# A change to a kernel

A Trainium2 kernel in raw Bass for eight cores. Each change is traced through the code before it is run; then its result is given, and at the end why.

## The inputs

From the reference program:

~~~python
kernel_name = 'mk_seq_postln_d1_jaxref_1024_683f3a'
def setup_inputs(seed: int = 0):
    np.random.seed(seed)
    _w = jnp.asarray
    def _L0_attn_setup():
        import jax, jax.numpy as jnp
        import numpy as np
        DIM = 1024
        NUM_HEADS = 16
        NUM_KV_HEADS = 2
        HEAD_DIM = DIM // NUM_HEADS
        REPEATS = NUM_HEADS // NUM_KV_HEADS
        WINDOW = 256
        HALF = WINDOW // 2
        BATCH, SEQ = (2, 2048)
        key = jax.random.key(seed)
        ks = jax.random.split(key, 9)
        sc = 1.0 / np.sqrt(DIM)
        return {'x': jax.random.normal(ks[0], (BATCH, SEQ, DIM), jnp.float32), 'Wq': jax.random.normal(ks[1], (DIM, NUM_HEADS * HEAD_DIM), jnp.float32) * sc, 'bq': jax.random.normal(ks[2], (NUM_HEADS * HEAD_DIM,), jnp.float32) * 0.01, 'Wk': jax.random.normal(ks[3], (DIM, NUM_KV_HEADS * HEAD_DIM), jnp.float32) * sc, 'bk': jax.random.normal(ks[4], (NUM_KV_HEADS * HEAD_DIM,), jnp.float32) * 0.01, 'Wv': jax.random.normal(ks[5], (DIM, NUM_KV_HEADS * HEAD_DIM), jnp.float32) * sc, 'bv': jax.random.normal(ks[6], (NUM_KV_HEADS * HEAD_DIM,), jnp.float32) * 0.01, 'Wo': jax.random.normal(ks[7], (DIM, DIM), jnp.float32) * sc, 'bo': jax.random.normal(ks[8], (DIM,), jnp.float32) * 0.01}
    _L0_attn_in = _L0_attn_setup()
    def _L0_ffn_setup():
        import jax, jax.numpy as jnp
        import numpy as np
        DIM = 1024
        def _reference_tuple_inner(x, W_r, W_k, W_v, mu_r, mu_k):
            B, T, C = x.shape
            x_prev = jnp.concatenate([jnp.zeros((B, 1, C), x.dtype), x[:, :-1, :]], axis=1)
            xr = mu_r * x + (1.0 - mu_r) * x_prev
            xk = mu_k * x + (1.0 - mu_k) * x_prev
            r = jax.nn.sigmoid(jnp.einsum('btc,dc->btd', xr, W_r))
            k = jnp.einsum('btc,dc->btd', xk, W_k)
            k_act = jnp.square(jax.nn.relu(k))
            out = r * jnp.einsum('btc,dc->btd', k_act, W_v)
            new_state = x[:, -1, :]
            return (out, new_state)
        key = jax.random.key(seed)
        ks = jax.random.split(key, 6)
        B, T, C = (8, 2048, DIM)
        x = jax.random.normal(ks[0], (B, T, C), dtype=jnp.float32)
        s = 1.0 / np.sqrt(C)
        W_r = jax.random.uniform(ks[1], (C, C), jnp.float32, -s, s)
        W_k = jax.random.uniform(ks[2], (C, C), jnp.float32, -s, s)
        W_v = jax.random.uniform(ks[3], (C, C), jnp.float32, -s, s)
        mu_r = jax.random.uniform(ks[4], (C,), jnp.float32)
        mu_k = jax.random.uniform(ks[5], (C,), jnp.float32)
        return {'x': x, 'W_r': W_r, 'W_k': W_k, 'W_v': W_v, 'mu_r': mu_r, 'mu_k': mu_k}
    _L0_ffn_in = _L0_ffn_setup()
    _d = {
        "L0_attn_x": _L0_attn_in["x"],
        "L0_attn_Wq": _L0_attn_in["Wq"],
        "L0_attn_bq": _L0_attn_in["bq"],
        "L0_attn_Wk": _L0_attn_in["Wk"],
        "L0_attn_bk": _L0_attn_in["bk"],
        "L0_attn_Wv": _L0_attn_in["Wv"],
        "L0_attn_bv": _L0_attn_in["bv"],
        "L0_attn_Wo": _L0_attn_in["Wo"],
        "L0_attn_bo": _L0_attn_in["bo"],
        "L0_ffn_W_r": _L0_ffn_in["W_r"],
        "L0_ffn_W_k": _L0_ffn_in["W_k"],
        "L0_ffn_W_v": _L0_ffn_in["W_v"],
        "L0_ffn_mu_r": _L0_ffn_in["mu_r"],
        "L0_ffn_mu_k": _L0_ffn_in["mu_k"],
    }
    _x0 = _d["L0_attn_x"]
    _d["L0_attn_x"] = jax.random.normal(jax.random.fold_in(jax.random.key(seed), 1), (4, 4096, 1024), dtype=_x0.dtype)
    del _x0
    return _d
~~~

## The kernel

This version passes the check below. Parts that the changes do not touch are left out, as marked.

~~~python
import numpy as np
import concourse.bass as bass
import concourse.mybir as mybir
from concourse.bass_utils import run_bass_kernel_spmd
from contextlib import ExitStack
F32 = mybir.dt.float32
BF16 = mybir.dt.bfloat16
AF = mybir.ActivationFunctionType
ALU = mybir.AluOpType
D = 1024
KC = 8
B_ = 4
S = 4096
T = 2048
NT = 16
NR = NT + 1
# ... lines 17 to 22 stand in the diff
HSTEP = 16
NSTEP = 8 * NT + 1
HROW = 2
NH = 4
F0 = 58
BIG = 1.0e30
def pos(t, i):
    n = 8 * t + i
    return n + (n >= HSTEP)
def step(n):
    if n == HSTEP:
        return None
    return divmod(n - (n > HSTEP), 8)
def row_tile(a):
    return a if a < HROW else a - 1
def q_group(t):
    return 0 if t < 2 else 1 + (t - 2) // 4
def key_group(t):
# ... lines 41 to 50 stand in the diff
AV_AT = {}
for _n, _t, _h in AV:
    AV_AT.setdefault(_n, []).append((_t, _h))
def row_last_av(a):
    return AV_INDEX[(None, 0)] if a == HROW else AV_INDEX[(row_tile(a), 1)]
def row_first_av(a):
    return AV_INDEX[(None, 0)] if a == HROW else AV_INDEX[(row_tile(a), 0)]
def plan_units():
    units, slots = [], {}
    def put(n, u):
        slots.setdefault(n, []).append(len(units))
        units.append(u)
    fixed = {}
    for a in range(NR):
        for b in range(2):
            fixed[o_slot(a) + b] = ("o", a, b)
    early = [("q", 0, dc) for dc in range(2, 8)] + [("K", 1, 0), ("V", 0, 0), ("V", 1, 0)]
# ... lines 68 to 75 left out
    put(-1, ("K", 0, 0))
# ... lines 77 to 79 left out
    while early or ffn:
        if n in fixed:
            put(n, fixed[n])
        elif n < F0:
# ... lines 84 to 89 left out
            put(n, ffn.pop(0))
        n += 1
    assert not early
    return units, slots, n
UNITS, SLOT, NUNIT = plan_units()
# ... lines 95 to 101 stand in the diff
    DVE_COUNT.append((DVE_COUNT[-1] if DVE_COUNT else 0) + (_u[0] not in BY_ACT))
def slot_of(u):
    return UNIT_SLOT[INDEX[u]]
def mix_slot(h):
    return (52, 83, 115, 143)[h]
def mix_plan():
    at = {}
    for h in range(NH):
        ops = [("d", h, 0), ("d", h, 1)] + [("xk", h, c) for c in range(8)] + [("xr", h, c) for c in range(8)]
        rate = 2
        for k, op in enumerate(ops):
            at.setdefault(mix_slot(h) + k // rate, []).append(op)
        at.setdefault(mix_slot(h) + 18 // rate, []).append(("prev", h, 0))
    return at
MIX = mix_plan()
def y_slot(a):
    n = o_slot(a) + 5
    t = row_tile(a)
    if a > HROW and t % 4 == 0 and t:
# ... lines 121 to 124 left out
def build_nc():
    nc = bass.Bass("TRN2", target_bir_lowering=False)
    st = ExitStack()
    def dram(name, shape, kind="ExternalInput"):
        return nc.dram_tensor(name, shape, F32, kind=kind)
    def sb(name, shape, dt=BF16):
        return st.enter_context(nc.sbuf_tensor(name, shape, dt))
    def sem(name):
        return st.enter_context(nc.semaphore(name))
    xt_in = [dram("xt%d" % g, [4, 128, 2 * XW[g]]) for g in range(5)]
    xres = dram("xres", [NR * 128, D])
    wq_in = dram("wq", [8, 128, D])
    wk_in = dram("wk", [128, D])
    wv_in = dram("wv", [128, D])
    wo_in = dram("wo", [KC, 128, D])
    wr_in = dram("wr", [KC, 128, D])
    wkf_in = dram("wkf", [KC, 128, D])
# ... lines 142 to 149 stand in the diff
    early = sb("early", [128, 4104])
    w16o = sb("w16o", [128, KC, D])
    w16r = sb("w16r", [128, KC, D])
    w16kf = sb("w16kf", [128, KC, D])
# ... lines 154 to 160 stand in the diff
    qh = sb("qh", [128, 64])
    ph = sb("ph", [128, 384])
    pth = sb("pth", [128, 3, 128])
    ao = sb("ao", [128, 2, 8, 128])
    zx = sb("zx", [128, 2, D], F32)
    yT = sb("yT", [128, KC, 528])
    krelu = sb("krelu", [128, 2, 512])
    zb = sb("zb", [128, 2, D], F32)
# ... lines 169 to 177 stand in the diff
    shal = sb("shal", [128, 2], F32)
    st1 = sb("st1", [128, 2, 12], F32)
    st2 = sb("st2", [128, 2, 12], F32)
    mhalf = sb("mhalf", [128, 1], F32)
    psc = st.enter_context(nc.psum_tensor("psc", [128, 4, 512], F32))
    po = st.enter_context(nc.psum_tensor("po", [128, 2, 512], F32))
    pm = st.enter_context(nc.psum_tensor("pm", [128, 2, 512], F32))
    def xt(g, kc, lo, hi):
        return bufx[:, g % 2, kc * XW[g] + lo:kc * XW[g] + hi]
    w16k = early[:, 0:1024].rearrange("p (a b) -> p a b", b=128)
    w16v = early[:, 1024:2048].rearrange("p (a b) -> p a b", b=128)
    q0 = early[:, 2048:2048 + 8 * 257].rearrange("p (a b) -> p a b", b=257)
    dif = early[:, 0:4096].rearrange("p (a b) -> p a b", b=512)
    xk = bufx[:, 1, :].rearrange("p (a b) -> p a b", b=512)
# ... lines 192 to 198 stand in the diff
    d_wk, d_wv, d_wo = sem("d_wk"), sem("d_wv"), sem("d_wo")
    d_wr, d_wkf, d_wvf = sem("d_wr"), sem("d_wkf"), sem("d_wvf")
    d_wq = [sem("d_wq%d" % j) for j in range(8)]
    d_x0 = [sem("d_x0%d" % j) for j in range(4)]
    d_xt = [None] + [sem("d_xt%d" % g) for g in range(1, 5)]
# ... lines 204 to 224 stand in the diff
                e.wait_ge(s_ex, n - 1)
            if n == HSTEP:
                e.wait_ge(s_qh, 1)
                for g in range(2):
                    mm = e.matmul(psc[64 * g:64 * g + 64, 2 * (n % 2), 0:KB], qh[64 * g:64 * g + 64, :],
                                  k16[64 * g:64 * g + 64, 0:KB], start=True, stop=False,
                                  tile_position=(64 * g, 64 * g), skip_group_check=True)
                for g in range(2):
                    mm = masked(n, 0, g, g, 1)
                mm.then_inc(s_qk, 1)
                return
            t, i = step(n)
            if i == 0:
                e.wait_ge(s_ea, ACT_COUNT[INDEX[("K", key_group(t), 0)]])
            if t in (0, 2, 6, 10, 14):
                e.wait_ge(s_ea, ACT_COUNT[INDEX[("q", q_group(t), i)]])
            for x in range(2):
                for g in range(2):
                    s = g ^ x
                    lo = 128 * t + 64 * x
                    if t < 2:
                        q = q0[64 * g:64 * g + 64, i, 1 + lo:65 + lo]
                    else:
                        q = qy[64 * g:64 * g + 64, t, i, 64 * x:64 * x + 64]
                    mm = e.matmul(psc[64 * s:64 * s + 64, 2 * (n % 2) + x, 0:KB], q,
                                  k16[64 * g:64 * g + 64, 64 + lo:64 + lo + KB],
                                  start=True, stop=False, tile_position=(64 * g, 64 * s),
                                  skip_group_check=True)
            for x in range(2):
                for g in range(2):
                    mm = masked(n, x, g, g ^ x, 0)
            mm.then_inc(s_qk, 1)
        def unit(u):
            kind, a, b = UNITS[u]
            bank = u % 2
            if u >= 2:
                if UNITS[u - 2][0] in BY_ACT:
# ... lines 262 to 278 stand in the diff
                for kc in range(KC):
                    mm = e.matmul(pm[:, bank, 0:QHI[a] - QLO[a]],
                                  bufq[:, b, 128 * kc:128 * kc + 128],
                                  xt(a, kc, QLO[a], QHI[a]),
                                  start=(kc == 0), stop=(kc == KC - 1))
            elif kind == "o":
# ... lines 285 to 288 left out
                for kc in range(KC):
                    mm = e.matmul(pm[:, bank, :], ao[:, a % 2, kc, :], w16o[:, kc, 512 * b:512 * b + 512],
                                  start=(kc == 0), stop=(kc == KC - 1))
            elif kind == "k":
                if a == 0 and b == 0:
                    e.wait_ge(d_wkf, 128)
                for kc in range(KC):
                    if b == 0:
                        e.wait_ge(s_mix, 16 * a + kc + 1)
                    mm = e.matmul(pm[:, bank, :], w16kf[:, kc, 128 * b:128 * b + 128], xk[:, kc, :],
                                  start=(kc == 0), stop=(kc == KC - 1))
            elif kind == "r":
# ... lines 301 to 305 left out
                for kc in range(KC):
                    mm = e.matmul(pm[:, bank, :], xr[:, kc, 128 * t:128 * t + 128],
                                  w16r[:, kc, 512 * b:512 * b + 512],
                                  start=(kc == 0), stop=(kc == KC - 1))
            else:
# ... lines 311 to 313 left out
                if a == 0 and b == 0:
                    e.wait_ge(d_wvf, 128)
                for kc in range(KC):
                    mm = e.matmul(pm[:, bank, :], kact[:, kc, 128 * t:128 * t + 128],
# ... lines 318 to 330 stand in the diff
                    for g in range(2):
                        s = g ^ x
                        e.matmul(po[64 * g:64 * g + 64, x, 0:256],
                                 v16[:, t + 1 + x + k, 64 * g:64 * g + 64],
                                 pt[:, pairs, 3 * x + k, 64 * s:64 * s + 64],
                                 start=(k == 0), stop=False,
                                 tile_position=(0, 64 * g), skip_group_check=True)
            for x in range(2):
                for g in range(2):
                    s = g ^ x
                    mm = e.matmul(po[64 * g:64 * g + 64, x, 0:256],
                                  v16[64 * x:64 * x + 64, t + 3 - 2 * x, 64 * g:64 * g + 64],
                                  pt[64 * x:64 * x + 64, pairs, 2, 64 * s:64 * s + 64],
                                  start=False, stop=True,
                                  tile_position=(64 * x, 64 * g), skip_group_check=True)
# ... lines 346 to 352 stand in the diff
                             pth[:, 1 + k, 64 * g:64 * g + 64:8],
                             start=(k == 0), stop=False,
                             tile_position=(0, 64 * g), skip_group_check=True)
            for g in range(2):
                mm = e.matmul(po[64 * g:64 * g + 64, 0, 0:8], v16[64:128, 0, 64 * g:64 * g + 64],
                              pth[64:128, 0, 64 * g:64 * g + 64:8],
                              start=False, stop=True,
                              tile_position=(64, 64 * g), skip_group_check=True)
            mm.then_inc(s_av, 1)
        for u in SLOT[-1]:
            unit(u)
        e.wait_ge(d_mask, 16)
        e.wait_ge(d_ident, 16)
        scores(0)
        for n in range(NSLOT):
            if n + 1 < NSTEP:
# ... lines 369 to 374 stand in the diff
                else:
                    values(t, half)
    def scalar(e):
        e.add_instruction(mybir.InstLoadActFuncSet(
            name=nc.get_next_instruction_name(), act_func_set_id=0, ins=[], outs=[]))
        def exps(n):
            if n == HSTEP:
                e.wait_ge(s_mx, n + 1)
                e.activation(ph[:, 64:384], psc[:, 2 * (n % 2), 0:KB], AF.Exp,
                             bias=nmax[:, n % 4, 0:1],
# ... lines 385 to 392 stand in the diff
                                 bias=nmax[:, n % 4, x:x + 1],
                                 accum_out=sall[:, t % 2, 2 * i + x:2 * i + x + 1])
            a.then_inc(s_ex, 1)
        def evac(u):
            kind, a, b = UNITS[u]
            if kind not in BY_ACT:
# ... lines 399 to 422 stand in the diff
                        e.wait_ge(d_cols, 16)
                    e.activation(q0[:, b, :], src[:, 0:257], AF.Identity,
                                 bias=bq_s[:, b:b + 1]).then_inc(s_ea, 1)
                else:
                    w = QHI[a]
                    t0 = 2 + 4 * (a - 1)
                    e.activation(qy[:, t0:t0 + w // 128, b, :],
                                 src[:, 0:w].rearrange("p (t c) -> p t c", c=128),
                                 AF.Identity, bias=bq_s[:, b:b + 1]).then_inc(s_ea, 1)
            elif kind == "k":
                e.activation(krelu[:, b % 2, :], src, AF.Relu).then_inc(s_ea, 1)
            else:
                if a == 0 and b == 0:
                    e.wait_ge(s_mm, INDEX[("q", 4, 7)] + 1)
                if a >= 2 and b == 0:
                    e.wait_ge(s_ed, DVE_COUNT[INDEX[("v", a - 2, 1)]])
                e.activation(th[a % 2][:, 512 * b:512 * b + 512], src, AF.Tanh,
                             scale=0.5).then_inc(s_ea, 1)
        def square(h, dc):
            e.wait_ge(s_ea, ACT_COUNT[INDEX[("k", h, dc)]])
            if h >= 1 and dc == 0:
                e.wait_ge(s_mm, INDEX[("v", 4 * h - 1, 1)] + 1)
            if h == 0 and dc == 0:
                e.wait_ge(s_mm, INDEX[("q", 4, 7)] + 1)
            e.activation(kact[:, dc, :], krelu[:, dc % 2, :], AF.Square).then_inc(s_ka, 1)
        def ao_out(t, half):
            k = AV_INDEX[(t, half)]
            e.wait_ge(s_av, k + 1)
# ... lines 451 to 458 stand in the diff
                             AF.Copy).then_inc(s_ao, 1)
                return
            e.activation(ao[:, a % 2, 4 * half:4 * half + 4, :].rearrange("p i (x q) -> p x i q", q=64),
# ... lines 462 to 469 stand in the diff
            for t, half in AV_AT.get(n - 1, ()):
                ao_out(t, half)
            if n < NSTEP:
                exps(n)
            for u in SLOT.get(n - 1, ()):
                if UNITS[u][0] == "k":
                    square(UNITS[u][1], UNITS[u][2])
            for a in range(NR):
                if n == o_slot(a) + 2:
                    e.wait_ge(s_ed, DVE_COUNT[INDEX[("o", a, 1)]])
                    e.activation(y_place(a), zx[:, a % 2, :], AF.Square,
                                 accum_out=st1[:, a % 2, 2:3]).then_inc(s_sq1, 1)
                if n == o_slot(a) + 4:
                    e.wait_ge(s_ln1, a + 1)
                    e.activation(y_place(a), zx[:, a % 2, :], AF.Identity, scale=st1[:, a % 2, 8:9],
                                 bias=st1[:, a % 2, 9:10]).then_inc(s_y, 1)
            for r in range(NT):
                if n == slot_of(("v", r, 1)) + 1:
                    e.wait_ge(s_z2, r + 1)
                    e.activation(junk[:, :], zb[:, r % 2, :], AF.Square,
                                 accum_out=st2[:, r % 2, 2:3]).then_inc(s_sq2, 1)
                if n == slot_of(("v", r, 1)) + 3:
                    e.wait_ge(s_ln2, r + 1)
                    e.activation(zb[:, r % 2, :], zb[:, r % 2, :], AF.Identity,
                                 scale=st2[:, r % 2, 8:9],
                                 bias=st2[:, r % 2, 9:10]).then_inc(s_o, 1)
            for u in SLOT.get(n, ()):
# ... lines 497 to 509 stand in the diff
            e.tensor_reduce(nmax[:, n % 4, 0:b], psc[:, 2 * (n % 2):2 * (n % 2) + b, 0:KB],
                            mybir.AxisListType.X, ALU.max, negate=True).then_inc(s_mx, 1)
        def recip(t, j):
            e.wait_ge(s_ex, pos(t, 2 * j + 1) + 1)
            e.reciprocal(rall[:, t % 2, 4 * j:4 * j + 4], sall[:, t % 2, 4 * j:4 * j + 4]).then_inc(s_rc, 1)
        def norm(t, j, i):
            if i % 2 == 0:
                e.wait_ge(s_rc, 4 * t + j + 1)
            for x in range(2):
                p = p16[:, i, KB * x:KB * x + KB]
                op = e.tensor_scalar(p, p, rall[:, t % 2, 2 * i + x:2 * i + x + 1], None, ALU.mult)
            if i % 2 == 1:
                op.then_inc(s_nm, 1)
        def norm_halo():
            e.wait_ge(s_ex, HSTEP + 1)
            e.reciprocal(shal[:, 1:2], shal[:, 0:1]).then_inc(s_rch, 1)
            e.wait_ge(s_rch, 1)
            e.tensor_scalar(ph[:, 64:384], ph[:, 64:384], shal[:, 1:2], None, ALU.mult).then_inc(s_nmh, 1)
        def evac(u):
            kind, a, b = UNITS[u]
            if kind in BY_ACT:
# ... lines 531 to 540 stand in the diff
                e.wait_ge(s_ea, ACT_COUNT[INDEX[("r", a, b)]])
                if a >= 2 and b == 0:
                    e.wait_ge(d_out[a % 2], 16 * (a // 2))
                e.scalar_tensor_tensor(zb[:, a % 2, 512 * b:512 * b + 512],
                                       th[a % 2][:, 512 * b:512 * b + 512], 1.0, src,
                                       ALU.add, ALU.mult).then_inc(s_ed, 1)
                if b == 1:
                    e.wait_ge(s_ed, DVE_COUNT[u])
                    e.scalar_tensor_tensor(zb[:, a % 2, :], zb[:, a % 2, :], 0.5,
                                           qy[:, a, :, :].rearrange("p a b -> p (a b)"),
                                           ALU.mult, ALU.add,
                                           accum_out=st2[:, a % 2, 0:1]).then_inc(s_z2, 1)
        def mix(op, h, c):
            if op == "d":
                if c == 0:
                    for t in range(4):
                        e.wait_ge(d_yT[t], 16 * (h + 1))
                    if h == 0:
                        e.wait_ge(d_yh, 16)
                        e.wait_ge(s_mm, INDEX[("V", 4, 0)] + 1)
                        e.wait_ge(s_qk, pos(2, 0))
                e.tensor_tensor(dif[:, 4 * c:4 * c + 4, :], yT[:, 4 * c:4 * c + 4, 16:528],
                                yT[:, 4 * c:4 * c + 4, 15:527], ALU.subtract).then_inc(s_d, 1)
            elif op == "prev":
                e.wait_ge(s_mix, 16 * h + 16)
                e.tensor_copy(yT[:, :, 15:16], yT[:, :, 527:528]).then_inc(s_pc, 1)
            else:
                if op == "xk" and c in (0, 4):
                    e.wait_ge(s_d, 2 * h + 1 + c // 4)
                if c == 0:
                    last = [("q", 3, 7), ("k", h - 1, 7)] if op == "xk" else [("q", 4, 7), ("r", 4 * h - 1, 1)]
                    e.wait_ge(s_mm, INDEX[last[h >= 1]] + 1)
# ... lines 573 to 582 stand in the diff
                        recip(t, j)
                        norm(t, j, 2 * j)
                    if n == pos(t, 2 * j + 1) + 2:
                        norm(t, j, 2 * j + 1)
            if n == HSTEP - 4:
                e.wait_ge(s_ea, ACT_COUNT[INDEX[("q", 0, 7)]])
                e.tensor_copy(qh[:, :].rearrange("p (i r) -> p i r", r=8),
                              q0[:, :, 0:1].broadcast_to([128, 8, 8])).then_inc(s_qh, 1)
            if n == HSTEP + 1:
                norm_halo()
            for op in MIX.get(n, ()):
                mix(*op)
            for u in SLOT.get(n, ()):
                evac(u)
    def gpsimd(e):
        def x_piece(g, j):
            w = 2 * XW[g]
            e.dma_start(bufx[:, g % 2, w * j:w * j + w], xt_in[g].ap()[j]) \
                .then_inc(d_x0[j] if g == 0 else d_xt[g], 16)
        def wq_piece(j):
            e.dma_start(bufq[:, j, :], wq_in.ap()[j]).then_inc(d_wq[j], 16)
        e.dma_start(early[:, 0:1024], wk_in.ap()).then_inc(d_wk, 16)
# ... lines 605 to 607 left out
        e.dma_start(mask[:, :, :, :], mask_in.ap()).then_inc(d_mask, 16)
        e.dma_start(ident[:, :], ident_in.ap()).then_inc(d_ident, 16)
        for j in range(1, 4):
            wq_piece(j)
        e.dma_start(early[:, 1024:2048], wv_in.ap()).then_inc(d_wv, 16)
# ... lines 613 to 616 left out
        e.dma_start(bo_s[:, :], bo_in.ap()).then_inc(d_bo, 16)
        n_p = 0
        def small(ins):
            nonlocal n_p
            n_p += 1
            ins.then_inc(s_p, 1)
            e.wait_ge(s_p, n_p)
        def mean(stat, two):
            total = stat[:, 0:1]
            if two:
                small(e.tensor_tensor(stat[:, 3:4], stat[:, 0:1], stat[:, 1:2], ALU.add))
                total = stat[:, 3:4]
            small(e.tensor_scalar(stat[:, 4:5], total, -1.0 / D, 0.0, ALU.mult, ALU.add))
            small(e.tensor_tensor(stat[:, 5:6], stat[:, 4:5], stat[:, 4:5], ALU.mult))
        def rstd(stat, masked, done):
            small(e.tensor_scalar(stat[:, 6:7], stat[:, 2:3], 1.0 / D, 1e-5, ALU.mult, ALU.add))
            small(e.tensor_tensor(stat[:, 7:8], stat[:, 6:7], stat[:, 5:6], ALU.subtract))
            if masked:
                small(e.tensor_tensor(stat[:, 10:11], stat[:, 7:8], mhalf[:, :], ALU.pow))
                small(e.tensor_tensor(stat[:, 8:9], stat[:, 10:11], m_lo, ALU.mult))
# ... lines 637 to 652 stand in the diff
                if n == 8:
                    e.wait_ge(s_mm, INDEX[("V", 0, 0)] + 1)
# ... lines 655 to 662 stand in the diff
                x_piece(3, n - 19)
            if 23 <= n < 31:
                e.dma_start(w16kf[:, n - 23, :], wkf_in.ap()[n - 23]).then_inc(d_wkf, 16)
            if 34 <= n < 38:
                if n == 34:
                    e.wait_ge(s_mm, INDEX[("q", 2, 7)] + 1)
# ... lines 669 to 672 left out
                e.dma_start(w16vf[:, n - 47, :], wvf_in.ap()[n - 47]).then_inc(d_wvf, 16)
            for a in range(NR):
                if n == o_slot(a) + 2:
                    e.wait_ge(s_ed, DVE_COUNT[INDEX[("o", a, 1)]])
# ... lines 677 to 684 stand in the diff
                    mean(st2[:, r % 2, :], False)
                    e.wait_ge(s_sq2, r + 1)
# ... lines 687 to 698 stand in the diff
                e.wait_ge(s_av, AV_INDEX[(t - 1, j // 2)] + 1)
            e.dma_start(pt[:, 2 * j:2 * j + 2, :, :].rearrange("p a c q -> p (a c) q"),
                        p16[:, 2 * j:2 * j + 2, :].rearrange("p a b -> p (a b)"),
                        transpose=True).then_inc(d_pt[j], 16)
# ... lines 703 to 710 stand in the diff
                e.wait_ge(s_pc, h)
# ... lines 712 to 728 stand in the diff
            for r in range(NT):
                if n == slot_of(("v", r, 1)) + 4:
                    e.wait_ge(s_o, r + 1)
                    e.dma_start(out.ap()[128 * r:128 * r + 128, :], zb[:, r % 2, :]) \
                        .then_inc(d_out[r % 2], 16)
        e.wait_ge(d_out[0], 16 * NT // 2)
        e.wait_ge(d_out[1], 16 * NT // 2)
    with nc.Block() as block:
        @block.sync
        def _(e):
            sync(e)
        @block.gpsimd
        def _(e):
            gpsimd(e)
        @block.tensor
        def _(e):
            tensor(e)
        @block.scalar
        def _(e):
            scalar(e)
        @block.vector
        def _(e):
# ... lines 751 to 765 left out
def _host_inputs(L0_attn_x, L0_attn_Wq, L0_attn_bq, L0_attn_Wk, L0_attn_bk,
                 L0_attn_Wv, L0_attn_bv, L0_attn_Wo, L0_attn_bo,
                 L0_ffn_W_r, L0_ffn_W_k, L0_ffn_W_v, L0_ffn_mu_r, L0_ffn_mu_k):
    x = np.ascontiguousarray(np.asarray(L0_attn_x, dtype=np.float32))
    heads = np.array([h for i in range(8) for h in (i, 8 + i)])
    order = (heads[:, None] * 64 + np.arange(64)[None, :]).reshape(-1)
    wq = _rows_first(np.asarray(L0_attn_Wq, np.float32)[:, order])
    w = np.arange(KB)[None, :]
    masks = []
    for r in (np.arange(128)[:, None] % 64, np.full((128, 1), 63)):
        m = np.where((w >= r) & (w <= r + 255), 0.0, -BIG).reshape(128, 5, 64)
        masks.append(m[:, 0:5:4, :])
    shared = dict(
        wq=np.ascontiguousarray(wq.reshape(128, KC, 8, 128).transpose(2, 0, 1, 3)).reshape(8, 128, D),
        wk=_rows_first(np.asarray(L0_attn_Wk, np.float32)).reshape(128, D),
        wv=_rows_first(np.asarray(L0_attn_Wv, np.float32)).reshape(128, D),
        wo=_by_chunks(np.asarray(L0_attn_Wo, np.float32)[order, :]),
        wr=_by_chunks(np.asarray(L0_ffn_W_r, np.float32).T),
# ... lines 784 to 791 stand in the diff
    for core in range(8):
        b, h = divmod(core, 2)
        t0 = h * T
        lo = t0 - 192
        xp = np.zeros((XC, D), dtype=np.float32)
        s_lo, s_hi = max(lo, 0), min(lo + XC, S)
        xp[s_lo - lo:s_hi - lo, :] = x[b, s_lo:s_hi, :]
        xT = np.ascontiguousarray(xp.T).reshape(KC, 128, XC).transpose(1, 0, 2)
# ... lines 800 to 806 stand in the diff
        cols[:, 20:28] = np.asarray(L0_ffn_mu_k, np.float32).reshape(8, 128).T
        m = dict(shared)
        for g in range(5):
            xg = xT[:, :, XO[g]:XO[g] + XW[g]].reshape(128, 4, 2 * XW[g])
            m["xt%d" % g] = np.ascontiguousarray(xg.transpose(1, 0, 2))
        rows = [xp[192 + 128 * t:320 + 128 * t, :] for t in range(NT)]
        rows.insert(HROW, np.broadcast_to(xp[191:192, :], (128, D)))
        m["xres"] = np.ascontiguousarray(np.concatenate(rows, 0))
        m["cols"] = cols
        in_maps.append(m)
    return in_maps
def kernel(**inputs):
# ... lines 819 to 821 left out
    full = np.empty((B_, S, D), dtype=np.float32)
    for core in range(8):
# ... lines 824 to 826 left out
~~~

## The check

Each version is built for the chip and then run in the instruction-level simulator with its race detector on. The run must end, and the outputs must be finite and agree with the reference within bounds. A version can fail by a data race, a semaphore race, a deadlock, NaN or inf, wrong values, a read of memory that it has not written, or a refusal by the build. The simulator fills memory that was never written with NaN and refuses most reads of bytes that still belong to an earlier tile.

## Change 1, to the kernel above

~~~diff
--- before.py
+++ after.py
@@ -17,6 +17,8 @@
 XC = 2368
 XO = (0, 448, 960, 1472, 1984)
 XW = (448, 512, 512, 512, 384)
+VT = (4, 4, 4, 4, 3)
+TP = 6
 QLO = (191, 0, 0, 0, 0)
 QHI = (448, 512, 512, 512, 256)
 KB = 320
@@ -41,10 +43,18 @@
     return (t + 3) // 4
 def o_slot(a):
     if a <= HROW:
-        return (20, 23, 27)[a]
+        return (20, 23, 28)[a]
     return pos(row_tile(a), 7) + 8
+def zx_slot(a):
+    return 13 + 2 * a if a < 2 else o_slot(a - 2) + 5
 def av_slot(t, half):
     return pos(t, 4 * half + 3) + 5
+TPS = sorted([(pos(t, i) + 2 + (i % 2 == 0), t, i) for t in range(TP) for i in range(8)]
+             + [(HSTEP + 3, None, 0)], key=lambda x: x[0])
+TP_INDEX = {(t, i): k for k, (_, t, i) in enumerate(TPS)}
+TP_AT = {}
+for _n, _t, _i in TPS:
+    TP_AT.setdefault(_n, []).append((_t, _i))
 AV = sorted([(av_slot(t, h), t, h) for t in range(NT) for h in range(2)] + [(HSTEP + 6, None, 0)],
             key=lambda x: x[0])
 AV_INDEX = {(t, h): k for k, (_, t, h) in enumerate(AV)}
@@ -95,7 +105,7 @@
 INDEX = {u: k for k, u in enumerate(UNITS)}
 UNIT_SLOT = {k: n for n, us in SLOT.items() for k in us}
 NSLOT = NUNIT + 8
-BY_ACT = "KVqkr"
+BY_ACT = "Kqkr"
 ACT_COUNT, DVE_COUNT = [], []
 for _u in UNITS:
     ACT_COUNT.append((ACT_COUNT[-1] if ACT_COUNT else 0) + (_u[0] in BY_ACT))
@@ -142,8 +152,9 @@
     wvf_in = dram("wvf", [KC, 128, D])
     cols_in = dram("cols", [128, 32])
     bo_in = dram("bo", [128, D])
+    bv_in = dram("bv", [128, 128])
     mask_in = dram("mask", [128, 2, 2, 64])
-    ident_in = dram("ident", [128, 64])
+    ident_in = dram("ident", [128, 128])
     out = dram("out", [T, D], "ExternalOutput")
     bufx = sb("bufx", [128, 2, 4096])
     bufq = sb("bufq", [128, 8, D])
@@ -154,7 +165,6 @@
     w16vf = sb("w16vf", [128, KC, D])
     qy = sb("qy", [128, NT, 8, 128])
     k16 = sb("k16", [128, XC])
-    vt = sb("vt", [128, 512])
     v16 = sb("v16", [128, 19, 128])
     p16 = sb("p16", [128, 8, 2 * KB])
     pt = sb("pt", [128, 8, 5, 128])
@@ -169,9 +179,10 @@
     junk = sb("junk", [128, D])
     bo_s = sb("bo_s", [128, D], F32)
     mask = sb("mask_s", [128, 2, 2, 64])
-    ident = sb("ident_s", [128, 64])
+    ident = sb("ident_s", [128, 128])
     cols = sb("cols_s", [128, 32], F32)
-    bkm = sb("bkm", [128, 4], F32)
+    bv_b = sb("bv_b", [128, 128], F32)
+    bkm = sb("bkm", [128, 2], F32)
     nmax = sb("nmax", [128, 4, 2], F32)
     sall = sb("sall", [128, 2, 16], F32)
     rall = sb("rall", [128, 2, 16], F32)
@@ -192,7 +203,9 @@
     xr = bufx[:, 0, :].rearrange("p (a b) -> p a b", b=512)
     kact = bufq[:, 0:4, :].rearrange("p a (b c) -> p (a b) c", c=512)
     th = [bufq[:, 4 + 2 * h:6 + 2 * h, :].bitcast(F32).rearrange("p a b -> p (a b)") for h in range(2)]
-    bq_s, bk_s, bv_s = cols[:, 0:8], cols[:, 8:9], cols[:, 9:10]
+    def ptp(k, c):
+        return psc[:, 2 * (k % 2) + c // 3, 320 + 64 * (c % 3):384 + 64 * (c % 3)].bitcast(BF16)
+    bq_s, bk_s = cols[:, 0:8], cols[:, 8:9]
     m_lo, m_hi = cols[:, 10:11], cols[:, 11:12]
     mur_s, muk_s = cols[:, 12:20], cols[:, 20:28]
     d_cols, d_mask, d_ident, d_bo = sem("d_cols"), sem("d_mask"), sem("d_ident"), sem("d_bo")
@@ -204,21 +217,22 @@
     d_xres = [sem("d_xres%d" % j) for j in range(2)]
     d_out = [sem("d_out%d" % j) for j in range(2)]
     d_pt = [sem("d_pt%d" % j) for j in range(4)]
-    d_pth, d_vt = sem("d_pth"), sem("d_vt")
+    d_bv = sem("d_bv")
     d_yT = [sem("d_yT%d" % j) for j in range(4)]
     d_yh = sem("d_yh")
-    s_qk, s_mm, s_av = sem("s_qk"), sem("s_mm"), sem("s_av")
+    s_qk, s_mm, s_av, s_tp = sem("s_qk"), sem("s_mm"), sem("s_av"), sem("s_tp")
     s_cst, s_mx, s_rc, s_nm = sem("s_cst"), sem("s_mx"), sem("s_rc"), sem("s_nm")
     s_rch, s_nmh, s_qh = sem("s_rch"), sem("s_nmh"), sem("s_qh")
+    s_te = sem("s_te")
     s_ed, s_z2, s_pc, s_d, s_mix = sem("s_ed"), sem("s_z2"), sem("s_pc"), sem("s_d"), sem("s_mix")
     s_ex, s_ea, s_ao, s_sq1 = sem("s_ex"), sem("s_ea"), sem("s_ao"), sem("s_sq1")
     s_y, s_ka, s_sq2, s_o = sem("s_y"), sem("s_ka"), sem("s_sq2"), sem("s_o")
-    s_p, s_ln1, s_ln2 = sem("s_p"), sem("s_ln1"), sem("s_ln2")
+    s_p, s_ln1, s_ln2, s_zx = sem("s_p"), sem("s_ln1"), sem("s_ln2"), sem("s_zx")
     def tensor(e):
         def masked(n, x, g, s, kind):
             edges = psc[64 * s:64 * s + 64, 2 * (n % 2) + x, 0:KB] \
                 .rearrange("p (c w) -> p c w", w=64)[:, 0:5:4, :]
-            return e.matmul(edges, ident[64 * g:64 * g + 64, :], mask[64 * g:64 * g + 64, kind, :, :],
+            return e.matmul(edges, ident[64 * g:64 * g + 64, 64 * g:64 * g + 64], mask[64 * g:64 * g + 64, kind, :, :],
                             start=False, stop=True, tile_position=(64 * g, 64 * s), skip_group_check=True)
         def scores(n):
             if n >= 2:
@@ -262,17 +276,27 @@
                     e.wait_ge(s_ea, ACT_COUNT[u - 2])
                 else:
                     e.wait_ge(s_ed, DVE_COUNT[u - 2])
-            if kind in "KV":
-                w, w_sem = (w16k, d_wk) if kind == "K" else (w16v, d_wv)
-                if kind == "K" and a >= 1:
+            if kind == "K":
+                if a >= 1:
                     e.wait_ge(d_xt[a], 64)
+                else:
+                    e.wait_ge(d_wk, 16)
+                for kc in range(KC):
+                    if a == 0 and kc % 2 == 0:
+                        e.wait_ge(d_x0[kc // 2], 16)
+                    mm = e.matmul(pm[:, bank, 0:XW[a]], w16k[:, kc, :], xt(a, kc, 0, XW[a]),
+                                  start=(kc == 0), stop=(kc == KC - 1))
+            elif kind == "V":
                 if a == 0:
-                    e.wait_ge(w_sem, 16)
-                for kc in range(KC):
-                    if a == 0 and kind == "K" and kc % 2 == 0:
-                        e.wait_ge(d_x0[kc // 2], 16)
-                    mm = e.matmul(pm[:, bank, 0:XW[a]], w[:, kc, :], xt(a, kc, 0, XW[a]),
-                                  start=(kc == 0), stop=(kc == KC - 1))
+                    e.wait_ge(d_wv, 16)
+                    for kc in range(KC):
+                        e.matmul(pm[64:128, bank, 0:128], xt(0, kc, 0, 64), w16v[:, kc, :],
+                                 start=(kc == 0), stop=(kc == KC - 1), tile_position=(0, 64))
+                for j in range(a == 0, VT[a]):
+                    lo = 128 * j - 64 * (a == 0)
+                    for kc in range(KC):
+                        mm = e.matmul(pm[:, bank, 128 * j:128 * j + 128], xt(a, kc, lo, lo + 128),
+                                      w16v[:, kc, :], start=(kc == 0), stop=(kc == KC - 1))
             elif kind == "q":
                 if a == 0:
                     e.wait_ge(d_wq[b], 16)
@@ -318,13 +342,28 @@
                                   w16vf[:, kc, 512 * b:512 * b + 512],
                                   start=(kc == 0), stop=(kc == KC - 1))
             mm.then_inc(s_mm, 1)
+        def p_chunks(t, i):
+            k = TP_INDEX[(t, i)]
+            if k >= 2:
+                e.wait_ge(s_te, k - 1)
+            if t is None:
+                e.wait_ge(s_nmh, 1)
+            else:
+                e.wait_ge(s_nm, 4 * t + i // 2 + 1)
+            p = ph if t is None else p16[:, i, :]
+            for c in range(3 if t is None else 5):
+                mm = e.transpose(ptp(k, c), p[:, 128 * c:128 * c + 128], ident[:, :])
+            mm.then_inc(s_tp, 1)
         def values(t, half):
             if AV_INDEX[(t, half)] >= 1:
                 e.wait_ge(s_ao, AV_INDEX[(t, half)])
-            e.wait_ge(d_pt[2 * half], 16 * (t + 1))
-            e.wait_ge(d_pt[2 * half + 1], 16 * (t + 1))
+            if t < TP:
+                e.wait_ge(s_te, TP_INDEX[(t, 4 * half + 3)] + 1)
+            else:
+                e.wait_ge(d_pt[2 * half], 16 * (t - TP + 1))
+                e.wait_ge(d_pt[2 * half + 1], 16 * (t - TP + 1))
             if half == 0:
-                e.wait_ge(d_vt, 16 * (min((t + 3) // 4, 4) + 1))
+                e.wait_ge(s_ed, DVE_COUNT[INDEX[("V", min((t + 3) // 4, 4), 0)]])
             pairs = slice(4 * half, 4 * half + 4)
             for x in range(2):
                 for k in range(2):
@@ -346,7 +385,7 @@
             mm.then_inc(s_av, 1)
         def values_halo():
             e.wait_ge(s_ao, AV_INDEX[(None, 0)])
-            e.wait_ge(d_pth, 16)
+            e.wait_ge(s_te, TP_INDEX[(None, 0)] + 1)
             for k in range(2):
                 for g in range(2):
                     e.matmul(po[64 * g:64 * g + 64, 0, 0:8], v16[:, 1 + k, 64 * g:64 * g + 64],
@@ -369,6 +408,8 @@
                 scores(n + 1)
             for u in SLOT.get(n, ()):
                 unit(u)
+            for t, i in TP_AT.get(n, ()):
+                p_chunks(t, i)
             for t, half in AV_AT.get(n, ()):
                 if t is None:
                     values_halo()
@@ -385,8 +426,10 @@
                              accum_out=shal[:, 0:1]).then_inc(s_ex, 1)
                 return
             t, i = step(n)
-            if t >= 1 and i % 2 == 0:
-                e.wait_ge(d_pt[i // 2], 16 * t)
+            if 1 <= t <= TP and i % 2 == 0:
+                e.wait_ge(s_tp, TP_INDEX[(t - 1, i + 1)] + 1)
+            elif t > TP and i % 2 == 0:
+                e.wait_ge(d_pt[i // 2], 16 * (t - TP))
             e.wait_ge(s_mx, n + 1)
             for x in range(2):
                 a = e.activation(p16[:, i, KB * x:KB * x + KB], psc[:, 2 * (n % 2) + x, 0:KB], AF.Exp,
@@ -399,24 +442,20 @@
                 return
             src = pm[:, u % 2, :]
             e.wait_ge(s_mm, u + 1)
-            if kind in "KV":
-                if a == 0 and kind == "K":
+            if kind == "K":
+                if a == 0:
                     e.wait_ge(s_cst, 1)
-                if a >= 1 and kind == "V":
-                    e.wait_ge(d_vt, 16 * a)
-                dst = k16[:, XO[a]:XO[a] + XW[a]] if kind == "K" else vt[:, 64 * (a == 0):64 * (a == 0) + XW[a]]
-                bias = bk_s if kind == "K" else bv_s
-                edge = bkm[:, 0:2] if kind == "K" else bkm[:, 2:4]
+                dst = k16[:, XO[a]:XO[a] + XW[a]]
                 if a == 0:
-                    e.activation(dst[:, 0:192], src[:, 0:192], AF.Identity, bias=edge[:, 0:1])
+                    e.activation(dst[:, 0:192], src[:, 0:192], AF.Identity, bias=bkm[:, 0:1])
                     e.activation(dst[:, 192:448], src[:, 192:448], AF.Identity,
-                                 bias=bias).then_inc(s_ea, 1)
+                                 bias=bk_s).then_inc(s_ea, 1)
                 elif a == 4:
-                    e.activation(dst[:, 0:256], src[:, 0:256], AF.Identity, bias=bias)
+                    e.activation(dst[:, 0:256], src[:, 0:256], AF.Identity, bias=bk_s)
                     e.activation(dst[:, 256:384], src[:, 256:384], AF.Identity,
-                                 bias=edge[:, 1:2]).then_inc(s_ea, 1)
+                                 bias=bkm[:, 1:2]).then_inc(s_ea, 1)
                 else:
-                    e.activation(dst, src, AF.Identity, bias=bias).then_inc(s_ea, 1)
+                    e.activation(dst, src, AF.Identity, bias=bk_s).then_inc(s_ea, 1)
             elif kind == "q":
                 if a == 0:
                     if b == 0:
@@ -451,8 +490,6 @@
             a = HROW if t is None else t + (t >= HROW)
             if a >= 2 and half == 0:
                 e.wait_ge(s_mm, INDEX[("o", a - 2, 1)] + 1)
-            if a == HROW + 2 and half == 0:
-                e.wait_ge(d_yh, 16)
             if t is None:
                 e.activation(ao[:, a % 2, :, :],
                              po[:, 0, 0:8].unsqueeze(2).broadcast_to([128, 8, 128]),
@@ -462,8 +499,7 @@
                          po[:, :, 0:256].rearrange("p x (i q) -> p x i q", q=64),
                          AF.Copy).then_inc(s_ao, 1)
         def y_place(a):
-            where = ao[:, a % 2, :, :] if a == HROW else qy[:, row_tile(a), :, :]
-            return where.rearrange("p a b -> p (a b)")
+            return junk[:, :] if a == HROW else qy[:, row_tile(a), :, :].rearrange("p a b -> p (a b)")
         for u in SLOT[-1]:
             evac(u)
         for n in range(NSLOT):
@@ -497,13 +533,10 @@
                 evac(u)
     def vector(e):
         e.memset(mhalf[:, :], -0.5)
-        e.memset(vt[:, 0:64], 0.0)
         e.memset(ph[:, 0:64], 0.0)
         e.wait_ge(d_cols, 16)
         e.tensor_tensor(bkm[:, 0:1], bk_s, m_lo, ALU.mult)
-        e.tensor_tensor(bkm[:, 1:2], bk_s, m_hi, ALU.mult)
-        e.tensor_tensor(bkm[:, 2:3], bv_s, m_lo, ALU.mult)
-        e.tensor_tensor(bkm[:, 3:4], bv_s, m_hi, ALU.mult).then_inc(s_cst, 1)
+        e.tensor_tensor(bkm[:, 1:2], bk_s, m_hi, ALU.mult).then_inc(s_cst, 1)
         def maxima(n):
             e.wait_ge(s_qk, n + 1)
             b = 1 if n == HSTEP else 2
@@ -531,10 +564,28 @@
                 return
             src = pm[:, u % 2, :]
             e.wait_ge(s_mm, u + 1)
-            if kind == "o":
+            if kind == "V":
+                def rows(p0, j0, j1, m):
+                    w = 128 * (j1 - j0)
+                    return e.scalar_tensor_tensor(
+                        v16[p0:128, 4 * a + j0:4 * a + j1, :],
+                        bv_b[p0:128, :].unsqueeze(1).broadcast_to([128 - p0, j1 - j0, 128]), m,
+                        src[p0:128, 128 * j0:128 * j0 + w].rearrange("p (j d) -> p j d", d=128),
+                        ALU.mult, ALU.add)
+                if a == 0:
+                    e.wait_ge(d_bv, 16)
+                    rows(64, 0, 1, m_lo[64:128, :])
+                    rows(0, 1, 2, m_lo)
+                    rows(0, 2, 4, 1.0).then_inc(s_ed, 1)
+                elif a == 4:
+                    rows(0, 0, 2, 1.0)
+                    rows(0, 2, 3, m_hi).then_inc(s_ed, 1)
+                else:
+                    rows(0, 0, 4, 1.0).then_inc(s_ed, 1)
+            elif kind == "o":
                 z = zx[:, a % 2, 512 * b:512 * b + 512]
                 if b == 0:
-                    e.wait_ge(d_xres[a % 2], 16 * (a // 2 + 1))
+                    e.wait_ge(s_zx, a + 1)
                 e.scalar_tensor_tensor(z, src, 1.0, z, ALU.mult, ALU.add,
                                        accum_out=st1[:, a % 2, b:b + 1]).then_inc(s_ed, 1)
             else:
@@ -573,10 +624,24 @@
                 dst, mu = (xk, muk_s) if op == "xk" else (xr, mur_s)
                 e.scalar_tensor_tensor(dst[:, c, :], dif[:, c, :], mu[:, c:c + 1],
                                        yT[:, c, 15:527], ALU.mult, ALU.add).then_inc(s_mix, 1)
+        def p_out(t, i):
+            k = TP_INDEX[(t, i)]
+            e.wait_ge(s_tp, k + 1)
+            if t is not None and t >= 1:
+                e.wait_ge(s_av, AV_INDEX[(t - 1, i // 4)] + 1)
+            dst = pth if t is None else pt[:, i, :, :]
+            last = 3 if t is None else 5
+            for c in range(0, last, 3):
+                w = min(3, last - c)
+                src = psc[:, 2 * (k % 2) + c // 3, 320:320 + 64 * w].bitcast(BF16)
+                op = e.tensor_copy(dst[:, c:c + w, :], src.rearrange("p (c q) -> p c q", q=128))
+            op.then_inc(s_te, 1)
         maxima(0)
         for n in range(NSLOT):
             if n + 1 < NSTEP:
                 maxima(n + 1)
+            for t, i in TP_AT.get(n - 1, ()):
+                p_out(t, i)
             for t in range(NT):
                 for j in range(4):
                     if n == pos(t, 2 * j + 1) + 1:
@@ -637,16 +702,11 @@
             else:
                 small(e.tensor_tensor(stat[:, 8:9], stat[:, 7:8], mhalf[:, :], ALU.pow))
             e.tensor_tensor(stat[:, 9:10], stat[:, 4:5], stat[:, 8:9], ALU.mult).then_inc(done, 1)
-        n_b = 0
-        def residual(a):
-            nonlocal n_b
-            if a >= 2:
-                e.wait_ge(s_y, a - 1)
+        def add_bias(a):
             if a == 0:
                 e.wait_ge(d_bo, 16)
-            small(e.tensor_copy(zx[:, a % 2, :], bo_s[:, :]))
-            e.dma_start(zx[:, a % 2, :], xres.ap()[128 * a:128 * a + 128, :],
-                        accum_op=ALU.add).then_inc(d_xres[a % 2], 16)
+            e.wait_ge(d_xres[a % 2], 16 * (a // 2 + 1))
+            e.tensor_tensor(zx[:, a % 2, :], zx[:, a % 2, :], bo_s[:, :], ALU.add).then_inc(s_zx, 1)
         e.wait_ge(s_cst, 1)
         for n in range(NSLOT):
             if 8 <= n < 12:
@@ -655,8 +715,6 @@
                 x_piece(2, n - 8)
             if 11 <= n < 19:
                 e.dma_start(w16o[:, n - 11, :], wo_in.ap()[n - 11]).then_inc(d_wo, 16)
-            if n in (12, 14):
-                residual((n - 12) // 2)
             if 19 <= n < 23:
                 if n == 19:
                     e.wait_ge(s_mm, INDEX[("q", 1, 7)] + 1)
@@ -677,8 +735,8 @@
                     mean(st1[:, a % 2, :], True)
                     e.wait_ge(s_sq1, a + 1)
                     rstd(st1[:, a % 2, :], a == HROW, s_ln1)
-                if n == o_slot(a) + 5 and a + 2 < NR:
-                    residual(a + 2)
+                if n == zx_slot(a) + 2:
+                    add_bias(a)
             for r in range(NT):
                 if n == slot_of(("v", r, 1)) + 1:
                     e.wait_ge(s_z2, r + 1)
@@ -687,12 +745,7 @@
                     rstd(st2[:, r % 2, :], False, s_ln2)
     def sync(e):
         e.dma_start(cols[:, :], cols_in.ap()).then_inc(d_cols, 16)
-        def v_transpose(g):
-            e.wait_ge(s_ea, ACT_COUNT[INDEX[("V", g, 0)]])
-            w = 384 if g == 4 else 512
-            if g == 0:
-                e.wait_ge(s_cst, 1)
-            e.dma_start(v16[:, 4 * g:4 * g + w // 128, :], vt[:, 0:w], transpose=True).then_inc(d_vt, 16)
+        e.dma_start(bv_b[:, :], bv_in.ap()).then_inc(d_bv, 16)
         def p_transpose(t, j):
             e.wait_ge(s_nm, 4 * t + j + 1)
             if t >= 1:
@@ -703,8 +756,7 @@
         def y_transpose(a):
             e.wait_ge(s_y, a + 1)
             if a == HROW:
-                e.dma_start(yT[:, :, 0:16], ao[0:16, a % 2, :, :].rearrange("p a b -> p (a b)"),
-                            transpose=True).then_inc(d_yh, 16)
+                e.dma_start(yT[:, :, 0:16], junk[0:16, :], transpose=True).then_inc(d_yh, 16)
                 return
             h, t = divmod(row_tile(a), 4)
             if h >= 1 and t == 0:
@@ -712,17 +764,18 @@
             e.dma_start(yT[:, :, 16 + 128 * t:144 + 128 * t],
                         qy[:, row_tile(a), :, :].rearrange("p a b -> p (a b)"),
                         transpose=True).then_inc(d_yT[t], 16)
+        def residual(a):
+            if a >= 2:
+                e.wait_ge(s_y, a - 1)
+            e.dma_start(zx[:, a % 2, :], xres.ap()[128 * a:128 * a + 128, :]).then_inc(d_xres[a % 2], 16)
         for n in range(NSLOT):
-            for t in range(NT):
+            for a in range(NR):
+                if n == zx_slot(a):
+                    residual(a)
+            for t in range(TP, NT):
                 for j in range(4):
                     if n == pos(t, 2 * j + 1) + 2:
                         p_transpose(t, j)
-            if n == HSTEP + 1:
-                e.wait_ge(s_nmh, 1)
-                e.dma_start(pth[:, :, :], ph[:, :], transpose=True).then_inc(d_pth, 16)
-            for u in SLOT.get(n - 1, ()):
-                if UNITS[u][0] == "V":
-                    v_transpose(UNITS[u][1])
             for a in range(NR):
                 if n == y_slot(a):
                     y_transpose(a)
@@ -784,8 +837,9 @@
         wkf=_by_chunks(np.asarray(L0_ffn_W_k, np.float32).T),
         wvf=_by_chunks(np.asarray(L0_ffn_W_v, np.float32).T),
         bo=np.ascontiguousarray(np.broadcast_to(np.asarray(L0_attn_bo, np.float32)[None, :], (128, D))),
+        bv=np.ascontiguousarray(np.broadcast_to(np.asarray(L0_attn_bv, np.float32)[None, :], (128, 128))),
         mask=np.stack(masks, 1).astype(np.float32),
-        ident=np.tile(np.eye(64, dtype=np.float32), (2, 1)),
+        ident=np.eye(128, dtype=np.float32),
     )
     bq = np.asarray(L0_attn_bq, np.float32)[order].reshape(8, 128).T
     in_maps = []
@@ -800,7 +854,6 @@
         cols = np.zeros((128, 32), dtype=np.float32)
         cols[:, 0:8] = bq
         cols[:, 8] = np.asarray(L0_attn_bk, np.float32)
-        cols[:, 9] = np.asarray(L0_attn_bv, np.float32)
         cols[:, 10] = 0.0 if h == 0 else 1.0
         cols[:, 11] = 1.0 if h == 0 else 0.0
         cols[:, 12:20] = np.asarray(L0_ffn_mu_r, np.float32).reshape(8, 128).T
~~~

### Trace

1. Hunks in order.
- Constants: `VT`, `TP = 6`; `o_slot(2)` goes 27→28; `zx_slot`; the `TPS`/`TP_INDEX`/`TP_AT` schedule; `BY_ACT` loses V.
- Buffers: `vt` goes, `bv_b` comes, `ident` becomes 128x128, `bkm` shrinks. `ptp` places bf16 chunks in columns 320:512 of the `psc` banks.
- Semaphores: `d_pth`, `d_vt` out; `d_bv`, `s_tp`, `s_te`, `s_zx` in.
- Tensor: `masked` slices `ident`; V is computed key-major; `p_chunks` is new; the `values` waits change.
- Scalar: the `exps` waits change, V evacuation goes, the `d_yh` wait goes, and `y_place(HROW)` becomes `junk`.
- Vector: V evacuation `rows`, `s_zx` wait, `p_out`.
- GpSimd: `add_bias`. Sync: plain residual DMA, and fewer transposes.
- Host: `bv` and the full identity.

2. V shapes. For a=0, j=1..3 gives lo = 64, 192, 320, and the first piece writes `pm[64:128, bank, 0:128]` from keys 0..63 at column tile 64. `m_lo` covers chunks 0 and 1, which are keys below 192; that matches the old edge. For a=4 there are 3 chunks, and chunk 2 starts at 1984+256 = 2240 = 192+2048, which is the `m_hi` edge. Index `4 * a + j` ends at 18 of 19. Each group completes before the next `start`, which clears bits and keeps data.

3. Is `v16[0:64, 0, :]`, no longer written, read? `values` starts at chunk 1; its half-chunk read for x=1 takes rows 64:128 of t+1, and for x=0 rows 0:64 of t+3. The halo reads `v16[64:128, 0, ...]`. No read meets the unwritten rows.

4. Operands of `rows`: `bv_b` fp32 in SBUF, a pointer scalar on the same start partition, and one PSUM input; only one tensor comes from PSUM, so the VectorE limit holds. `d_cols` and `d_bv` are awaited. `values` waits `s_ed` at the count of the V unit, and `DVE_COUNT` is rebuilt with V in it. The PE bank guard picks the semaphore by `BY_ACT`, so it follows too.

5. Schedule of the transposes. i=0 and i=1 of t=0 both land at slot 3, i=2,3 at slot 5. For t=1, i=6,7 land at 17, the halo at 19 (k=16), and t=2 starts at 20 with k=17. Order is monotone, so `s_tp`/`s_te` thresholds name the right items. `p_out` runs one slot later, before the norms.

6. Deadlock? At slot 3, `p_chunks` waits `s_nm >= 1`, from DVE slot 3, behind `maxima(4)`, which needs `scores(4)`, already issued by PE earlier in slot 3. At slot 5, k=2 waits `s_te >= 1`, from DVE slot 4. `p_out` for t=1, i=0 (DVE slot 12) waits `values(0,0)` at PE slot 8, which needs `s_te >= 4` from DVE slot 6. No cycle appears.

7. Hand-over at t=6. `exps` waits `s_tp` through t=6, then `d_pt` at 16*(t-6). For t=7 that is 16, the DMA of t=6. `values(6)` waits 16*(6-6+1) = 16. `p_transpose(6, j)` waits `s_av` of t=5 before overwriting `pt`. Counts agree. `pth` and `pt` layouts equal the former DMA layout, 5 chunks of 128 per pair.

8. Residual. `zx_slot` is 13, 15, 25, 28, 33; the bias runs two slots later at 15, 17, 27, 30, 35; `o_slot` is 20, 23, 28, 32, 40. `residual(a)` waits `s_y >= a - 1`, hence the reads of `zx` by row a-2 are over. `add_bias` waits the DMA at its full count and DVE waits `s_zx >= a + 1`. At slot 30 GpSimd does the row-2 statistics and then bias 3; the former needs only o(2), whose bias was slot 27, and the Square of that row. The chain is ordered.

9. `junk` is now read by the halo DMA and overwritten by a later Square. Could the overwrite come first? Square waits `s_z2`, whose DVE producer lies behind `mix` with `e.wait_ge(d_yh, 16)`. The removed `d_yh` wait protected `ao`, no longer the source. Ordered. The SBUF balance is -1024 + 128 + 512 - 8 bytes, so space shrinks.

10. PSUM. `ptp(k, c)` uses banks `2 * (k % 2) + c // 3`, the same banks as the scores, in other columns. The bytes are disjoint: scores take 0:320, chunks 320:512. Do PE writes and the other engines' reads of one bank have an order? Slot 3: PE issues `scores(4)` into banks 0 and 1, and then k=0 into banks 0 and 1, k=1 into banks 2 and 3. The k=0 wait is `s_nm >= 1` alone (no `s_te` at k=0). DVE raises it after `maxima(4)` and then the norms of slot 3.

11. ACT's `exps(4)` reads banks 0 and 1 as soon as `s_mx >= 5`, which `maxima(4)` raises before those norms finish. So while `exps(4)` reads `psc[:, 0, 0:KB]` and `psc[:, 1, 0:KB]`, PE may write `ptp(0, c)` in the same two banks, on all 128 partitions. No wait of `p_chunks` names `s_ex` for step 4; the latest indirect one is `scores(4)` waiting `s_ex >= 3`, which covers steps 0..2. `exps(3)` on banks 2 and 3 against k=1 is unordered likewise.

12. The mirror case: DVE `p_out(0, 0)` reads banks 0 and 1 in slot 4, where ACT is at `exps(4)` on those banks; its only gate is `s_tp`. In the original, `maxima`, `exps` and the next `scores` on a bank were chained by `s_qk`, `s_mx`, `s_ex`, so the sharing is new. The Trainium skill's PSUM page states that two different engines on one bank and one 32-partition quadrant collide even at disjoint columns, reads against reads included, and that the hardware does not arbitrate.

13. Do the transposes harm accumulation? A 2-byte transpose clears the bank's bits, but `scores` issues its start matmuls and `masked` before `p_chunks` in PE order, so no group is split. Output pairs are unit-step and word-aligned, so values land in place. By bytes alone the data would be right.

14. Weighing. Indices, counts, waits, layouts and space close. The one finding is the unordered bank sharing in `psc`, which arises at the first transposes in slot 3 and recurs through t=5. Whether the race detector judges PSUM by bank or by byte is not shown; by byte, the version would pass, its riskiest access being `p_out` on `pt`, closed by the `s_av` wait. The forecast is a bank conflict, with a pass nearly as likely.

Verdict before the run: it fails with a data race (chance of passing: 46 in 100).

### Result

The version failed with a data race.

~~~text
PsumBankConflict: PSUM bank conflict (core 0): PE WRITE(psc) and the earlier Activation READ(psc) both use PSUM bank 0, partitions 0-31, and nothing orders them: the earlier instruction is Activation instruction #17 and engine PE is only synchronized with Activation instructions through #13.
Prior Instruction I-4730 : ACT Activation out=[dt.bfloat16@p16_set+2560:[[5120, 128], [1, 320]], dt.float32@sall_set+8:[[32, 128], [1, 1]]] in=[dt.float32@psc_set:[[2048, 128], [1, 320]], dt.float32@nmax_set:[[8, 128], [1, 1]], 1, 0] func=ActivationFunctionType.Exp 
Current Instruction I-968 :  PE Matmult out=[dt.bfloat16@psc_set+640:[[4096, 128], [1, 128]]] in=[dt.bfloat16@ident_s_set:[[128, 128], [1, 128]], dt.bfloat16@p16_set:[[5120, 128], [1, 128]]] start_tensor_calc=True stop_tensor_calc=True is_transpose=True tile_size=(128, 128) tile_position=(0, 0) 
~~~

## Trying a fix

Step 11 found it: Activation #17 (I-4730, `p16` offset 2560) is `exps(4)` in bank 0; PE I-968 is `ptp(0, 0)`, synchronized only through #13. One transpose per slot, using that slot's parity between `exps(n)` and `scores(n + 2)`, also closes step 12.

~~~diff
--- before.py
+++ after.py
@@ -50,5 +50,5 @@
 def av_slot(t, half):
     return pos(t, 4 * half + 3) + 5
-TPS = sorted([(pos(t, i) + 2 + (i % 2 == 0), t, i) for t in range(TP) for i in range(8)]
+TPS = sorted([(pos(t, i) + 3, t, i) for t in range(TP) for i in range(8)]
              + [(HSTEP + 3, None, 0)], key=lambda x: x[0])
 TP_INDEX = {(t, i): k for k, (_, t, i) in enumerate(TPS)}
@@ -205,5 +205,5 @@
     th = [bufq[:, 4 + 2 * h:6 + 2 * h, :].bitcast(F32).rearrange("p a b -> p (a b)") for h in range(2)]
     def ptp(k, c):
-        return psc[:, 2 * (k % 2) + c // 3, 320 + 64 * (c % 3):384 + 64 * (c % 3)].bitcast(BF16)
+        return psc[:, 2 * (TPS[k][0] % 2) + c // 3, 320 + 64 * (c % 3):384 + 64 * (c % 3)].bitcast(BF16)
     bq_s, bk_s = cols[:, 0:8], cols[:, 8:9]
     m_lo, m_hi = cols[:, 10:11], cols[:, 11:12]
@@ -236,4 +236,6 @@
                             start=False, stop=True, tile_position=(64 * g, 64 * s), skip_group_check=True)
         def scores(n):
+            for tt, ti in TP_AT.get(n - 2, ()):
+                e.wait_ge(s_te, TP_INDEX[(tt, ti)] + 1)
             if n >= 2:
                 e.wait_ge(s_ex, n - 1)
@@ -347,4 +349,5 @@
             if k >= 2:
                 e.wait_ge(s_te, k - 1)
+            e.wait_ge(s_ex, TPS[k][0] + 1)
             if t is None:
                 e.wait_ge(s_nmh, 1)
@@ -634,13 +637,13 @@
             for c in range(0, last, 3):
                 w = min(3, last - c)
-                src = psc[:, 2 * (k % 2) + c // 3, 320:320 + 64 * w].bitcast(BF16)
+                src = psc[:, 2 * (TPS[k][0] % 2) + c // 3, 320:320 + 64 * w].bitcast(BF16)
                 op = e.tensor_copy(dst[:, c:c + w, :], src.rearrange("p (c q) -> p c q", q=128))
             op.then_inc(s_te, 1)
         maxima(0)
         for n in range(NSLOT):
+            for t, i in TP_AT.get(n - 1, ()):
+                p_out(t, i)
             if n + 1 < NSTEP:
                 maxima(n + 1)
-            for t, i in TP_AT.get(n - 1, ()):
-                p_out(t, i)
             for t in range(NT):
                 for j in range(4):
~~~

Slots 3 to 51 each hold one transpose. It waits for `exps(n)`; `scores(n + 2)` waits for its copy, so every access to those banks is chained. `p_out` now precedes `maxima(n + 2)`, without which the new wait would deadlock. The last pair of a half is copied in vector slot `pos + 4`, before `values` at `pos + 5`. The risks are a cycle through left-out unit placements, or a fault in the new V path that the early stop hid; a pass is more likely. Chance of passing: 77 in 100.

The patched version passed the check.

The run confirms that the reported pair is gone and that no second fault shows; the patched version was not run on a chip. The patch cures the fault and keeps the PE transposes of the six tiles and of the halo in `psc`. It gives up the overlap of a slot's transpose with its `exps(n)`. The kept `e.wait_ge(s_te, k - 1)` now repeats what `scores` has already waited for.

## Why change 1 failed

The Trainium skill's PSUM page sets the rule by bank and 32-partition quadrant, not by address, and the message applies the same rule. Before the change P was transposed by DMA from SBUF to SBUF, so `psc` held only the scores, and the accesses of the engines to each of its banks were chained.

By that page a TensorE write overlapping a ScalarE read there raises `PSUM_COLLISION` and mostly corrupts the read, so the results on a chip can be wrong if the two overlap (not run).

The trace in hindsight. Steps 10 and 11 decided it and hold: they name the banks, the lone `s_nm >= 1` wait and the reported pair.

The result settles the doubt in step 14: between two engines the detector judges PSUM by bank and quadrant, not by byte. The unordered `exps(3)` against k = 1 of step 11 and the `p_out` read of step 12 were not reported. The patched version orders both, since each transpose and its copy now lie between `exps(n)` and `scores(n + 2)` on the banks of that parity. The 46 percent pass chance leaned on that doubt, although the PSUM page already states the bank rule. No deciding step rested on left-out lines.

To carry over. When a change places new PSUM data in free columns of a bank already in use, check that every access to that bank and quadrant by another engine is ordered against it, since disjoint columns give no protection.
